# A change to a kernel

A Trainium2 kernel in raw Bass. Each change is traced through the code before it is run; then its result is given, and at the end why.

## The inputs

From the reference program:

~~~python
kernel_name = 'mk_decoder_postln_d4_seqx_r8_9a095b'
~~~

The reference program's inputs, by name, type and shape:

~~~text
x: float32 [16, 128, 128]
ctx_1024: float32 [16, 128, 128]
mask_BxSxS2_ik1: int32 [16, 128, 128]
mask_BxS2_if1: int32 [16, 128]
L0_attn_W_ih: float32 [80, 128]
L0_attn_W_hh: float32 [80, 20]
L0_attn_b_ih: float32 [80]
L0_attn_b_hh: float32 [80]
L0_attn_W_mu: float32 [3, 20]
L0_attn_b_mu: float32 [3]
L0_attn_W_sig: float32 [1, 20]
L0_attn_b_sig: float32 [1]
L0_xattn_Wq: float32 [128, 128]
L0_xattn_bq: float32 [128]
L0_xattn_Wk: float32 [128, 128]
L0_xattn_bk: float32 [128]
L0_xattn_Wv: float32 [128, 128]
L0_xattn_bv: float32 [128]
L0_xattn_Wo: float32 [128, 128]
L0_xattn_bo: float32 [128]
L0_ffn_g_info: float32 [12, 2, 128]
L0_ffn_W_qkv: float32 [128, 384]
L0_ffn_W_proj: float32 [128, 128]
L0_ffn_b_proj: float32 [128]
L1_attn_Wqkv: float32 [384, 128]
L1_attn_bqkv: float32 [384]
L1_attn_Wout: float32 [128, 128]
L1_attn_bout: float32 [128]
L1_attn_gamma: float32 [128]
L1_attn_beta: float32 [128]
L1_xattn_Wq: float32 [128, 128]
L1_xattn_bq: float32 [128]
L1_xattn_Wk: float32 [128, 128]
L1_xattn_bk: float32 [128]
L1_xattn_Wv: float32 [128, 128]
L1_xattn_bv: float32 [128]
L1_ffn_ln1_g: float32 [128]
L1_ffn_ln1_b: float32 [128]
L1_ffn_w1: float32 [512, 128]
L1_ffn_b1: float32 [512]
L1_ffn_ln2_g: float32 [512]
L1_ffn_ln2_b: float32 [512]
L1_ffn_w2: float32 [128, 512]
L1_ffn_b2: float32 [128]
L2_attn_q_w1: float32 [128, 512]
L2_attn_q_b1: float32 [512]
L2_attn_q_w2: float32 [512, 128]
L2_attn_q_b2: float32 [128]
L2_attn_k_w1: float32 [128, 512]
L2_attn_k_b1: float32 [512]
L2_attn_k_w2: float32 [512, 128]
L2_attn_k_b2: float32 [128]
L2_attn_v_w1: float32 [128, 512]
L2_attn_v_b1: float32 [512]
L2_attn_v_w2: float32 [512, 128]
L2_attn_v_b2: float32 [128]
L2_attn_proj_w: float32 [128, 128]
L2_attn_proj_b: float32 [128]
L2_xattn_Wq: float32 [128, 128]
L2_xattn_bq: float32 [128]
L2_xattn_Wk: float32 [128, 128]
L2_xattn_bk: float32 [128]
L2_xattn_Wv: float32 [128, 128]
L2_xattn_bv: float32 [128]
L2_xattn_Wo: float32 [128, 128]
L2_xattn_bo: float32 [128]
L2_ffn_ln1_g: float32 [128]
L2_ffn_ln1_b: float32 [128]
L2_ffn_w1: float32 [512, 128]
L2_ffn_b1: float32 [512]
L2_ffn_ln2_g: float32 [512]
L2_ffn_ln2_b: float32 [512]
L2_ffn_w2: float32 [128, 512]
L2_ffn_b2: float32 [128]
L3_attn_Wq: float32 [128, 128]
L3_attn_bq: float32 [128]
L3_attn_Wk: float32 [128, 8]
L3_attn_bk: float32 [8]
L3_attn_Wv: float32 [128, 8]
L3_attn_bv: float32 [8]
L3_attn_Wo: float32 [128, 128]
L3_attn_bo: float32 [128]
L3_xattn_ln_m_g: float32 [128]
L3_xattn_ln_m_b: float32 [128]
L3_xattn_ln_l_g: float32 [128]
L3_xattn_ln_l_b: float32 [128]
L3_xattn_Wq: float32 [128, 1024]
L3_xattn_Wkv: float32 [128, 2048]
L3_xattn_Wout: float32 [1024, 128]
L3_ffn_Wg: float32 [8, 128]
L3_ffn_W1: float32 [8, 512, 128]
L3_ffn_b1: float32 [8, 512]
L3_ffn_Wo: float32 [128, 256]
L3_ffn_bo: float32 [128]
~~~

## The kernel

This version passes the check below. Parts that the changes do not touch are left out, as marked.

~~~python
import math
from contextlib import ExitStack
import numpy as np
import concourse.bass as bass
from concourse import mybir
F32 = mybir.dt.float32
BF16 = mybir.dt.bfloat16
I32 = mybir.dt.int32
ACT = mybir.ActivationFunctionType
ALU = mybir.AluOpType
AXX = mybir.AxisListType.X
BATCH, TOK, DIM, HEADS = 16, 128, 128, 16
HD = DIM // HEADS
PAD = 32
GROUPS = HEADS * PAD // 128
PAIRS = BATCH // 2
LSTM_H, REG = 20, 5
# ... lines 18 to 22 left out
REG_ROWS = HEADS * REG
SCALE = 1.0 / math.sqrt(HD)
(S_LSTM, S_X0, S_REG, S_LIN, S_X1, S_FF1, S_MLP, S_SELF2, S_X2, S_FF2, S_MQA, S_LAT, S_MOE) = range(13)
# ... lines 26 to 30 left out
        self.at, end = {}, 0
# ... lines 32 to 38 left out
W_EARLY = Columns(("ih", 4 * LSTM_H), ("hh", 4 * LSTM_H), ("musig", 4), ("x0", 512), ("reg", 512),
                  ("lin", 512), ("x1", 384), ("ff1_up", FF), ("ff1_down", FF),
                  ("mlp_up", 3 * FF), ("mlp_down", 3 * FF), ("self2_out", DIM))
W_LATE = Columns(("lat_q", 1024), ("lat_k", 1024), ("lat_v", 1024), ("lat_out", 1024),
# ... lines 43 to 54 left out
CONST = Columns(("ident", 128), ("rel", 128), ("tri", 128), ("triT", 128), ("causal", 128),
                ("cos", 128), ("sin", 128), ("headmask", HEADS), ("tilemask", 4), ("foldmask", 4), ("blockmask", 128),
# ... lines 57 to 59 left out
ARENA = 11200
ATT = Columns(("kept", 512), ("x", 128), ("c", 128), ("xcT", 128), ("qT", 128), ("kT", 128),
              ("wide", 512), ("P", 2048), ("PT", 2048), ("O", 128), ("OnT", 128), ("r", 128),
              ("m", 16), ("rec", 16), ("stats", 8), ("mv", 4), ("rstd", 1), ("m2", 4),
              ("regq", REG_ROWS))
QKV_KEPT = ATT.size
KEPT_END = QKV_KEPT + PAIRS * 384
# ... lines 67 to 71 left out
assert MLP.size <= QKV_KEPT
# ... lines 73 to 81 left out
assert QKV_KEPT + FF1.size <= ARENA
FF2 = Columns(("h", 128), ("hbT", 64), ("u", FF), ("n", FF), ("nbT", FF // 2), ("xb", 128), ("r", 128), ("stats", 18),
              ("mv", 6), ("rstd", 3), ("peak", 2), ("unit", 2), ("scale", 2), ("back", 2))
assert QKV_KEPT + FF2.size <= ARENA
LIN = Columns(("xT", 128), ("e", 256), ("f", 256), ("wide", 512), ("PT", 1024), ("OT", 512), ("O", 128), ("OnT", 128),
              ("rec", 16), ("xb", 128), ("yg", 128), ("r", 128), ("stats", 12), ("mv", 4), ("rstd", 2))
LIN_AT = QKV_KEPT + 1344
# ... lines 89 to 91 left out
def decoder(nc, x_tok, x_T, ctx_tok, ctx_T, mask, mask_row, w_early, w_late, w_last, w_rest, bias, cols, rows,
            const, out, last=S_MOE):
    ctx = ExitStack()
    with ctx:
# ... lines 96 to 104 left out
        WA = sb("WA", [128, max(W_EARLY.size, W_LATE.size)])
# ... lines 106 to 112 left out
        arena = [sb(f"arena{s}", [128, ARENA]) for s in range(2)]
# ... lines 114 to 116 left out
        negrow_b = sb("negrow_b", [128, REG_ROWS], BF16)
# ... lines 118 to 131 left out
        ps = [[ctx.enter_context(nc.psum_tensor(f"ps{s}_{k}", [128, 512], F32)) for k in range(4)]
              for s in range(2)]
        ident = C[:, CONST("ident")]
        def cst(name):
            return C[:, CONST(name)]
        def heads(ap, h=4):
            return ap.rearrange("p (h k) -> p h k", h=h)
# ... lines 139 to 180 left out
        oT_sb = sem("oT_sb")
# ... lines 182 to 206 left out
        reg_q = sem("reg_q")
        side_ok = sem("side_ok")
        kept_ps = sem("kept_ps")
# ... lines 210 to 255 left out
        kept_sb = sem("kept_sb")
# ... lines 257 to 291 left out
        def v_(s, cols, name, of=0, width=None):
            return arena[s][:, cols(name, of, width)]
# ... lines 294 to 296 left out
        def stage_x(pool, sub, cols, with_ctx=None, i=None):
# ... lines 298 to 305 left out
        def rstd(pool, wait_sem, done_sem, run, i, s, cols, n=1, d=0):
            pool.wait_ge(wait_sem, nth(run, i, s + d))
            nc.gpsimd.tensor_tensor(v_(s, cols, "rstd", 0, n), v_(s, cols, "mv", 1, 2 * n - 1)[:, ::2] if n > 1
                                    else v_(s, cols, "mv", 1, 1),
                                    cst("minushalf")[:, 0:n], ALU.pow).then_inc(done_sem, 1)
# ... lines 311 to 317 left out
        def norm(dve, s, cols, dst, src, at=0):
            return nc.vector.tensor_scalar(dst, src, v_(s, cols, "mv", 2 * at, 1),
                                           v_(s, cols, "rstd", at, 1), ALU.subtract, ALU.mult)
        def norm_affine(dve, s, cols, dst, src, gamma, beta, at=0):
# ... lines 322 to 349 left out
        def transpose_x(pe, sub, i, s, cols, src="x", bank=0):
            pe.wait_ge(staged, nth(staged_run[sub], i, s))
            nc.tensor.transpose(ps[s][bank][:, 0:128], v_(s, cols, src), ident).then_inc(xT_ps, 1)
# ... lines 353 to 365 left out
        def qkT_of(s):
            a = ATT.at["qT"][0]
            return arena[s][:, a:a + 256]
# ... lines 369 to 377 left out
        def has(n):
            return 0 <= n < BATCH
        def att_steps():
            return range(-2, BATCH + 2)
        def of_run(run, n, each=1, part=None):
            return (run * BATCH + n) * each + (each if part is None else part)
        def own_heads(s):
            return arena[s][:, VAUG].rearrange("p (h d) -> p h d", h=HEADS)
# ... lines 386 to 389 left out
        def kept_of(sub, n, m):
            if sub == S_REG:
                g, q = n // 4, n % 4
                at = QKV_KEPT + 1536 * (g % 2) + 512 * m + 128 * q
                return arena[g // 2][:, at:at + 128]
            at = QKV_KEPT + 384 * (n // 2) + 128 * m
            return arena[n % 2][:, at:at + 128]
        def kept_count(sub, n, m):
            return 3 * MLP_GROUPS * kept_run[sub] + 3 * (n // MLP_SEQS) + m + 1
        def side_of(n):
            at = ATT.at["P"][0] + 1024 + 64 * n
            return arena[0][:, at:at + 64].bitcast(BF16)
        def reg_(n, name, width=128):
            return v_(n % 2, ATT, name, 0, width)
        def satt_pool(pool, sub, kind):
            st = st_run[sub]
            def wides(n):
                if kind == "kept":
                    if n == 0 and sub == S_SELF2:
                        pool.wait_ge(mlp_out, 3 * MLP_GROUPS)
                    pool.wait_ge(kept_sb, kept_count(sub, n, 0))
                    if n > 1 or sub == S_REG:
                        pool.wait_ge(oT_ps, of_run(att_run[sub], n - 2))
# ... lines 413 to 416 left out
                nc.gpsimd.tensor_tensor(heads(v_(n % 2, ATT, "P", WIDE_Q, 512)),
                                        src.unsqueeze(1).broadcast_to([128, 4, 128]),
                                        cst("tilemask").unsqueeze(2).broadcast_to([128, 4, 128]),
                                        ALU.mult).then_inc(q_wide, 1)
            def finish(n):
                pool.wait_ge(var_ok, of_run(tail_run[sub], n))
                nc.gpsimd.tensor_tensor(v_(n % 2, ATT, "rstd"), v_(n % 2, ATT, "mv", 1, 1), cst("minushalf")[:, 0:1],
                                        ALU.pow).then_inc(rstd_ok, 1)
            def side(n):
                nc.gpsimd.tensor_scalar(side_of(n), side_T[:, 1, :], cst("seqmask")[:, n:n + 1], None,
                                        ALU.mult).then_inc(side_ok, 1)
            if sub == S_REG:
# ... lines 429 to 431 left out
            for k in att_steps():
                if sub == S_MQA and has(k + 1):
                    wides(k + 1)
                if has(k - 2):
                    finish(k - 2)
                    if sub == S_X0 and k - 2 >= BATCH - 2:
                        sim_product(pool, k - BATCH)
                if sub != S_MQA and has(k + 2):
# ... lines 440 to 445 stand in the diff
            def rows(t):
                return slice(32 * t, 32 * t + 32)
            def keys_of(n):
                return kept_of(sub, n, 1) if kind == "kept" else v_(n % 2, ATT, "kT")
            def entered(n):
                if sub == S_X0:
                    pe.wait_ge(var_ok, of_run(tail_run[S_LSTM], BATCH - 2 + n))
                elif sub == S_X2 and n == 1:
                    pe.wait_ge(y_read, of_run(st_run[S_SELF2], BATCH - 2))
                elif sub == S_MQA and n == 0:
# ... lines 456 to 485 left out
            def scores(n):
                z = n % 2
                pe.wait_ge(q_wide, of_run(st, n))
                if kind == "kept":
                    pe.wait_ge(kept_sb, kept_count(sub, n, 1))
                    if n == 1:
                        pe.wait_ge(kept_sb, kept_count(sub, BATCH - 1, 2))
                else:
                    pe.wait_ge(v_sb, of_run(a, n))
                if sub == S_REG:
                    pe.wait_ge(reg_Tsb, n + 1)
                if n == 0:
                    if sub == S_REG:
                        pe.wait_ge(kept_sb, kept_count(S_REG, 4, 2))
                        pe.wait_ge(y_read, of_run(st_run[S_X0], BATCH - 1))
                    if sub == S_X2:
                        pe.wait_ge(y_read, of_run(st_run[S_SELF2], BATCH - 1))
                elif n == 1:
# ... lines 504 to 517 left out
                if mask_kind == "sides":
                    pe.wait_ge(side_ok, n + 1)
                    for t in ORDER:
                        nc.tensor.matmul(heads(ps[z][t][:, :]), side_T[rows(t), 0, :],
                                         side_of(n)[rows(t), :].unsqueeze(1).broadcast_to([32, 4, 128]), start=False,
                                         stop=True, skip_group_check=True).then_inc(s_ps, 1)
                elif mask_kind is not None:
                    for t in ORDER:
                        r = (maskadd[:, n:n + 1, :].broadcast_to([128, 4, 128])
                             if mask_kind == "full" else causal_b[:, :].unsqueeze(1).broadcast_to([128, 4, 128]))
                        nc.tensor.matmul(heads(ps[z][t][:, :]), ident_b[:, :], r, start=False, stop=True,
# ... lines 529 to 534 stand in the diff
                s = n % 2
                for t in T_ORDER:
                    nc.tensor.matmul(ps[s][t][:, :], keys_of(n)[rows(t), :], v_(s, ATT, "P", WIDE_Q, 512)[rows(t), :],
                                     start=True, stop=False, skip_group_check=True)
                if mask_kind == "sides":
                    for t in T_ORDER:
                        nc.tensor.matmul(heads(ps[s][t][:, :]), side_of(n)[rows(t), :],
                                         side_T[rows(t), 0, :].unsqueeze(1).broadcast_to([32, 4, 128]), start=False,
                                         stop=False, skip_group_check=True)
                elif mask_kind is not None:
                    l = causal_b[:, :] if mask_kind == "causal" else maskadd[:, n, :]
                    for t in T_ORDER:
                        nc.tensor.matmul(heads(ps[s][t][:, :]), l,
                                         ident_b[:, :].unsqueeze(1).broadcast_to([128, 4, 128]), start=False,
# ... lines 549 to 571 left out
            def heads_T(n):
                s = n % 2
                pe.wait_ge(oT_sb, of_run(a, n))
# ... lines 575 to 578 left out
            def turned(n):
                pe.wait_ge(o_sb, of_run(a, n))
                to = ps[(n + 1) % 2][0][:, 256:384]
                if sub != S_REG:
# ... lines 583 to 586 left out
                nc.tensor.matmul(to, reg_(n, "wide")[0:REG_ROWS, :], cst("regsel")[0:REG_ROWS, :], start=False, stop=True,
                                 skip_group_check=True).then_inc(on_ps, 1)
            def output(n):
# ... lines 590 to 593 left out
                mm = add_bias(y, bias_name, 384, 128) if bias_name else add_bias(y, "reg_out" if sub == S_REG else "self2_out")
                mm.then_inc(y_ps, 1)
            def reg_scores(n):
                pe.wait_ge(side_ok, n + 1)
                pe.wait_ge(reg_q, n // 4 + 1)
                bank = ps[n % 2][1][0:REG_ROWS, 0:128]
                nc.tensor.matmul(bank, reg_rows[:, REG_ROWS * n:REG_ROWS * n + REG_ROWS], keys_of(n), start=True, stop=False,
# ... lines 601 to 606 stand in the diff
                                    ident[0:REG_ROWS, 0:REG_ROWS]).then_inc(reg_T, 1)
            def reg_values(n):
                pe.wait_ge(v_sb, of_run(a, n))
                return nc.tensor.matmul(ps[(n - 1) % 2][1][0:REG_ROWS, 256:384], reg_(n, "c", REG_ROWS),
                                        own_heads(n % 2)[:, :, 0:HD], start=True, stop=True, skip_group_check=True)
            early = T_ORDER if sub == S_MQA else T_ORDER[:2]
            for k in att_steps():
# ... lines 614 to 616 left out
                if sub == S_REG and has(k + 1):
# ... lines 618 to 622 left out
                if sub == S_X0 and k == BATCH - 1:
# ... lines 624 to 638 left out
                if has(k + 2):
                    front_qk(k + 2)
                if sub == S_REG and k + 1 < BATCH:
                    if has(k + 1):
                        mm = reg_values(k + 1)
# ... lines 644 to 649 stand in the diff
                    heads_T(k)
                if has(k + 2):
                    front_v(k + 2)
                if has(k - 1):
                    output(k - 1)
                if sub == S_X0 and k == BATCH - 1:
# ... lines 656 to 658 left out
        def satt_act(act, sub, kind):
            a, st = att_run[sub], st_run[sub]
            for k in att_steps():
                s, n = k % 2, k + 2
                if has(k):
                    act.wait_ge(mT_ps, of_run(st, k))
                    nc.scalar.copy(m_rows[s][:, :], ps[(k + 1) % 2][2][:, 0:128]).then_inc(mT_sb, 1)
                if sub == S_REG and has(k + 1):
                    act.wait_ge(reg_T, k + 2)
                    nc.scalar.copy(reg_(k + 1, "c", REG_ROWS), ps[(k + 1) % 2][1][:, 128:128 + REG_ROWS]).then_inc(reg_Tsb, 1)
# ... lines 669 to 675 left out
                if has(k - 1):
                    act.wait_ge(on_ps, of_run(a, k - 1))
                    nc.scalar.copy(v_((k - 1) % 2, ATT, "OnT"), ps[s][0][:, 256:384]).then_inc(on_sb, 1)
                if sub == S_X0 and k == BATCH - 1:
                    sim_turned(act, 1, ps[0][3])
                if has(n) and kind != "kept":
                    nc.scalar.copy(v_(s, ATT, "xcT"), x_part(sub, n)).then_inc(xT_sb, 1)
                if has(k):
                    act.wait_ge(oT_ps, of_run(a, k))
                    nc.scalar.copy(v_(s, ATT, "P", OT, 512), ps[s][2][:, :]).then_inc(oT_sb, 1)
                if has(n):
                    if kind == "kept":
                        act.wait_ge(kept_sb, kept_count(sub, n, 2))
                        v = kept_of(sub, n, 2)
                    else:
                        if sub != S_MQA:
                            act.wait_ge(qkv_ps, of_run(qkv_run[sub], n, 2, 2 if n == 0 else 1))
                            nc.scalar.copy(qkT_of(s), ps[s][1][:, 0:256]).then_inc(qk_sb, 1)
                        act.wait_ge(qkv_ps, of_run(qkv_run[sub], n, 2, 2))
                        if has(k - 1):
# ... lines 696 to 706 stand in the diff
                    sim_squared(act, 0, ps[0][2])
        def satt_dve(dve, sub, kind):
            a, st = att_run[sub], st_run[sub]
            def rope(n):
                z = n % 2
                dve.wait_ge(qkv_ps, of_run(qkv_run[sub], n, 2, 1))
                qk, turn = qkT_of(z), v_(z, ATT, "P", TURN, 256)
                for dst, at, table in ((qk, 0, "cos"), (turn, 256, "sin")):
                    nc.vector.tensor_tensor(heads(dst, 2), heads(ps[z][1][:, at:at + 256], 2),
                                            cst(table).unsqueeze(1).broadcast_to([128, 2, 128]), ALU.mult)
                dve.drain()
                nc.vector.tensor_tensor(qk, qk, turn, ALU.add).then_inc(qk_sb, 1)
            def maxima(n, of, to):
                z = n % 2
                for m in range(of, to):
                    t = ORDER[m]
                    dve.wait_ge(s_ps, of_run(a, n, GROUPS, m + 1))
                    nc.vector.tensor_reduce(v_(z, ATT, "m", 4 * t, 4), heads(ps[z][t][:, :]), AXX, ALU.max)
            def cut_up(n):
                m = heads(v_(n % 2, ATT, "m"))
                cut = m_cols[n % 2][:, :].rearrange("p (t c) -> p t c", c=PAD)
                dve.drain()
                nc.vector.tensor_copy(cut[:, :, 0:4], m)
                dve.drain()
                nc.vector.tensor_tensor(cut[:, :, 4:8], m, cut[:, :, 0:4], ALU.subtract).then_inc(m_cut, 1)
            def divided(n):
# ... lines 733 to 738 left out
                to, each = v_(z, ATT, "O").rearrange("p (h d) -> p h d", d=HD), rec.unsqueeze(2).broadcast_to([128, HEADS, HD])
                if sub == S_REG:
                    nc.vector.scalar_tensor_tensor(to, o[:, :, 0:HD], cst("regscale"), each, ALU.mult,
# ... lines 742 to 755 left out
            def reg_masked(n):
                m2 = v_(n % 2, ATT, "m2")
                nc.vector.reciprocal(m2[0:REG_ROWS, 3:4], m2[0:REG_ROWS, 1:2])
                dve.drain()
                nc.vector.scalar_tensor_tensor(reg_(n, "wide")[0:REG_ROWS, :], ps[(n - 1) % 2][1][0:REG_ROWS, 256:384],
                                               m2[0:REG_ROWS, 3:4], cst("blockmask")[0:REG_ROWS, :], ALU.mult,
                                               ALU.mult).then_inc(reg_om, 1)
            def reg_max(n):
                m2 = v_(n % 2, ATT, "m2")
                nc.vector.tensor_reduce(m2[0:REG_ROWS, 2:3], ps[n % 2][1][0:REG_ROWS, 0:128], AXX, ALU.max)
# ... lines 766 to 773 stand in the diff
                    divided(k - 1)
                if sub == S_X0 and k == BATCH:
                    sim_norms(dve, 0)
                if has(k - 2):
                    added(k - 2)
                if has(k + 1):
                    maxima(k + 1, 0, 2)
                if sub == S_X0 and k == BATCH + 1:
                    sim_norms(dve, 1)
                if has(k - 2):
# ... lines 784 to 789 stand in the diff
                        reg_masked(k + 1)
                    if has(k + 2):
                        reg_max(k + 2)
        xt_run = {S_X0: 0, S_X1: 1, S_X2: 2, S_MQA: 3, S_LAT: 4}
        staged_run = {S_LSTM: 0, S_X1: 1}
        att_run = {S_X0: 0, S_REG: 1, S_SELF2: 2, S_X2: 3, S_MQA: 4}
        qkv_run = {S_X0: 0, S_X2: 1, S_MQA: 2}
        qk_run = {S_X0: 0, S_X2: 1, S_MQA: 2}
        st_run = {S_X0: 0, S_REG: 1, S_SELF2: 2, S_X2: 3, S_MQA: 4}
        kept_run = {S_REG: 0, S_SELF2: 1}
        mid_run = {S_LSTM: 0, S_LAT: 1}
        tail_run = {S_LSTM: 0, S_X0: 1, S_REG: 2, S_X1: 3, S_SELF2: 4, S_X2: 5,
                    S_MQA: 6, S_LAT: 7, S_MOE: 8}
        def name_cols(name, of=0, width=None):
            c = W_EARLY if name in W_EARLY.at else W_REST if name in W_REST.at else W_LATE
            return c(name, of, width)
        def loads(sp):
            sp.dma_start(bias_cols[:, :], bias).then_inc(bias_in, 16)
            sp.dma_start(WA[:, 0:164], w_early[:, 0:164]).then_inc(first_in, 16)
# ... lines 809 to 815 left out
            sp.dma_start(WA[:, W_EARLY("ff1_up", 0, 2 * FF)], w_early[:, W_EARLY("ff1_up", 0, 2 * FF)]).then_inc(loaded, 16)
# ... lines 817 to 819 left out
            sp.dma_start(arena[1][:, 0:2048].bitcast(I32), mask).then_inc(mask_in, 16)
            sp.dma_start(arena[1][0:1, 2048:4096].bitcast(I32), mask_row).then_inc(mask_in, 16)
# ... lines 822 to 825 left out
            a, b = 164, W_EARLY.at["ff1_up"][0]
            sp.dma_start(WA[:, a:b], w_early[:, a:b]).then_inc(rest_in, 16)
            a = W_EARLY.at["mlp_up"][0]
            sp.dma_start(WA[:, a:W_EARLY.size], w_early[:, a:]).then_inc(rest_in, 16)
# ... lines 830 to 833 left out
        def W_of(name, of=0, width=None):
            return (WA if name in W_EARLY.at or name in W_LATE.at else WB)[:, name_cols(name, of, width)]
# ... lines 836 to 849 left out
        def start_dve(dve):
# ... lines 851 to 872 left out
            nc.vector.tensor_copy(causal_b[:, :], cst("causal"))
            nc.vector.tensor_copy(pick_b[:, :, :], cst("foldmask").unsqueeze(2).broadcast_to([128, 4, 128]))
            nc.vector.tensor_copy(negrow_b[:, :], cst("second").broadcast_to([128, REG_ROWS]))
# ... lines 876 to 882 left out
        def mean_dve(dve, n):
# ... lines 884 to 891 left out
            elif n == 2:
                dve.wait_ge(w_mean, 1)
                nc.vector.tensor_scalar(mean, ps[1][1][:, 0:4], 1.0 / (DIM * FF), 1e-5, ALU.mult, ALU.max)
            elif n == 3:
# ... lines 896 to 898 left out
        ones_f = arena[0][:, KEPT_END:KEPT_END + 128]
        bias_cols = arena[1][:, 4096:4096 + BIAS_COLS]
        bias_parts = arena[1][:, 4352:4352 + (3 * BIAS_COLS + 1) // 2].bitcast(BF16)[:, 0:3 * BIAS_COLS].rearrange(
            "p (k n) -> p k n", k=3)
        gsq = arena[1][:, 8192:8320]
        abs_out = arena[1][:, 8320:8320 + FF]
        sim_all = arena[0][:, KEPT_END + 128:KEPT_END + 640].rearrange("p (a b h) -> p a b h", a=2, b=BATCH)
        pos4 = arena[0][:, KEPT_END + 640:KEPT_END + 704].rearrange("p (a b) -> p a b", a=4)
        sides = arena[0][:, KEPT_END + 704:KEPT_END + 960].rearrange("p (s t c) -> p s t c", s=2, t=4)
        side_T = arena[0][:, KEPT_END + 960:KEPT_END + 1088].bitcast(BF16).rearrange("p (s q) -> p s q", s=2)
        reg_rows = arena[1][:, KEPT_END:KEPT_END + BATCH * REG_ROWS]
        sim_y = arena[1][:, KEPT_END + 1280:KEPT_END + 1536]
        sim_z = arena[1][:, KEPT_END + 1536:KEPT_END + 1792]
        def start_pool(pool):
# ... lines 913 to 923 left out
            m32, m32_row = arena[1][:, 0:2048].bitcast(I32), arena[1][0:1, 2048:4096].bitcast(I32)
# ... lines 925 to 933 left out
            nc.gpsimd.tensor_tensor(small[:, 32:48], small[:, 16:32], cst("minushalf"), ALU.pow)
# ... lines 935 to 937 left out
            nc.gpsimd.tensor_tensor(g3, g3, small[:, 32:48].unsqueeze(2).broadcast_to([128, HEADS, HD]), ALU.mult)
# ... lines 939 to 959 left out
            for s in range(2):
                gap()
                nc.gpsimd.memset(arena[s][:, VAUG], 0.0)
                pool.drain()
                nc.gpsimd.memset(arena[s][:, VAUG].rearrange("p (h d) -> p h d", h=HEADS)[:, :, HD:HD + 1], 1.0)
# ... lines 965 to 974 left out
        ms_all = arena[1][0:BATCH, 8832:9344].rearrange("p (t n) -> p t n", n=4)
        scan_t = arena[1][0:BATCH, 9344:10112].rearrange("p (n t) -> p n t", n=6)
        FOLD_FROM = 96
        fold_beta = arena[0][:, 4096:4096 + FF]
        fold_sums = ps[1][1]
        def ff1_down(t):
            return WA[:, W_EARLY("ff1_down", 128 * t, 128)]
# ... lines 982 to 1010 left out
        def lstm_pe(pe):
            pe.wait_ge(bias_rows, 48)
            pe.wait_ge(const_b, 1)
            def bank(half, gt):
# ... lines 1015 to 1020 left out
            def inputs(it, half, gt):
                xs = xT_all[:, :, bass.ds(it * STEPS + half * HALF, HALF)].rearrange("p b t -> p t b")
                o = bank(half % 2, gt)
# ... lines 1024 to 1034 left out
            for g in range(TOK):
# ... lines 1036 to 1038 left out
                for gt in range(4):
                    mm = nc.tensor.matmul(bank(k // HALF, gt)[:, k % HALF, :], W_of(*weights("hh", gt)), h,
# ... lines 1041 to 1047 left out
                elif HALF <= k < HALF + 4 and it + 1 < TOK // STEPS:
# ... lines 1049 to 1073 left out
        def lstm_dve(dve):
# ... lines 1075 to 1093 left out
            nc.vector.tensor_tensor(z, ms_bank[0:BATCH, :].rearrange("p (t n) -> p t n", n=4),
                                    R[0:BATCH, ROWS("mu_b")].unsqueeze(1).broadcast_to([BATCH, TOK, 4]), ALU.add)
# ... lines 1096 to 1100 left out
            nc.vector.tensor_tensor(scan_t[:, 2, :], scan_t[:, 2, :], cst("step")[0:BATCH, :], ALU.mult)
# ... lines 1102 to 1136 left out
        def pos_act(act):
            def front(i, d):
                for s in range(2):
# ... lines 1140 to 1142 left out
                    nc.scalar.activation(v_(s, ATT, "P", 0, 128), cst("rel"), ACT.Square,
# ... lines 1144 to 1147 left out
            def body(i, ahead):
# ... lines 1149 to 1152 left out
                for s in range(2):
                    act.wait_ge(pos_T, nth(0, i, s))
                    nc.scalar.copy(v_(s, ATT, "PT", 0, 128), ps[s][0][:, 0:128]).then_inc(pos_T_sb, 1)
# ... lines 1156 to 1168 left out
        def pos_dve(dve):
            def front(i, d):
                for s in range(2):
                    dve.wait_ge(pos_w, nth(0, i, s + d))
                    nc.vector.tensor_tensor(v_(s, ATT, "P", 128, 128), v_(s, ATT, "P", 0, 128), cst("tri"),
# ... lines 1174 to 1189 left out
                    tail_norm(dve, tail_run[S_LSTM], i, s, ATT)
            pairs(dve, front, body)
        all_done = 2 + BATCH
        def sim_xT(g):
            return xT_all[:, 4 * g:4 * g + 4, :].rearrange("p b t -> p (b t)")
# ... lines 1195 to 1201 stand in the diff
            for q in range(4):
                mm = nc.tensor.transpose(bank[:, 128 * q:128 * q + 128], x_all[:, 4 * g + q, :], ident)
            mm.then_inc(group_T, 1)
        def sim_query(pe, g, bank):
            pe.wait_ge(group_T_sb, g + 1)
            for q in range(4):
# ... lines 1208 to 1255 stand in the diff
        def sim_squared(act, g, bank):
            act.wait_ge(sim_q, g + 1)
            if g > 1:
                act.wait_ge(sim_n2, g - 1)
# ... lines 1260 to 1271 stand in the diff
                                     sim_all[:, 0, 8 * h:8 * h + 8, :].rearrange("p b h -> p (b h)"),
                                     ACT.Sqrt).then_inc(sim_root_ok, 1)
            sim_turned(act, 2, ps[0][3])
# ... lines 1275 to 1287 stand in the diff
                pool.wait_ge(sim_mid_dot, g - 1)
# ... lines 1289 to 1305 stand in the diff
                                    sim_(g, "sq").rearrange("p (h d) -> p h d", d=HD), AXX, ALU.add).then_inc(sim_n2, 1)
        def sim_dve(dve):
            def dots(g):
                dve.wait_ge(sim_dot, g + 1)
                nc.vector.tensor_reduce(sim_all[:, 1, 4 * g:4 * g + 4, :].rearrange("p b h -> p (b h)"),
# ... lines 1311 to 1337 left out
            nc.vector.tensor_scalar(sim, sim, 1.0 / HEADS, None, ALU.mult).then_inc(sim_mid, 1)
            dve.wait_ge(sim_rows, 1)
            nc.vector.tensor_reduce(small[0:16, 64:65], sim_bank[0:16, REG:TOK], AXX, ALU.max)
            nc.vector.tensor_reduce(small[0:16, 65:66], sim_bank[0:16, REG:TOK], AXX, ALU.min)
# ... lines 1342 to 1359 left out
            notreg = cst("notreg")
# ... lines 1361 to 1370 left out
            for side in range(2):
                nc.vector.tensor_copy(sides[:, side, :, :],
                                           pos4[:, 2 * side:2 * side + 2, :].rearrange("p a b -> p (a b)").unsqueeze(1)
                                           .broadcast_to([128, 4, 32]))
# ... lines 1375 to 1396 left out
        def wide_pe(pe):
# ... lines 1398 to 1402 left out
            def front_qkv(i, d):
                for s in range(2):
                    pe.wait_ge(xT_sb, nth(xt_run[S_X1], i, s + d))
                    xT, cT, bank = v_(s, ATT, "xcT"), v_(s, ATT, "c"), ps[s][1]
                    for k, src in ((0, xT), (1, cT)):
                        nc.tensor.matmul(bank[:, 128 * k:128 * k + 128], WA[:, W_EARLY("x1", 128 * k, 128)], src,
                                         start=True, stop=False, skip_group_check=True)
                        nc.tensor.matmul(bank[:, 128 * k:128 * k + 128], bias3[:, BIAS("x1", 128 * k, 128)], ones3,
                                         start=False, stop=True, skip_group_check=True)
                    nc.tensor.matmul(bank[:, 256:384], cT, WA[:, W_EARLY("x1", 256, 128)], start=True, stop=False,
                                     skip_group_check=True)
                    add_bias(bank[:, 256:384], "x1", 256, 128).then_inc(w_qk, 1)
            def body(i, ahead):
                for s in range(2):
                    pe.wait_ge(w_qk_sb, nth(0, i, s))
                    bank = ps[s][2][:, 0:128]
                    nc.tensor.matmul(bank, v_(s, ATT, "wide", 0, 128), v_(s, ATT, "wide", 128, 128), start=True,
                                     stop=False, skip_group_check=True)
                    nc.tensor.matmul(bank, ones_b[:, :], x_at(mrow, i, s),
# ... lines 1422 to 1437 left out
        def wide_act(act):
            def front_x(i, d):
                for s in range(2):
                    act.wait_ge(xT_ps, nth(xt_run[S_X1], i, s + d))
                    nc.scalar.copy(v_(s, ATT, "xcT", 0, 128), ps[s][2][:, 0:128]).then_inc(xT_sb, 1)
            def front_qkv(i, d):
                for s in range(2):
                    act.wait_ge(w_qk, nth(0, i, s + d))
                    nc.scalar.copy(v_(s, ATT, "wide", 0, 384), ps[s][1][:, 0:384]).then_inc(w_qk_sb, 1)
            def body(i, ahead):
# ... lines 1448 to 1451 left out
                for s in range(2):
                    act.wait_ge(w_T, nth(0, i, s))
                    nc.scalar.copy(v_(s, ATT, "PT", 0, 128), ps[s][3][:, 0:128]).then_inc(w_Tsb, 1)
# ... lines 1455 to 1482 left out
        def f1_(n, name, of=0, width=None):
            c = FF1(name, of, width)
            return arena[n % 2][:, QKV_KEPT + c.start:QKV_KEPT + c.stop]
# ... lines 1486 to 1489 left out
        def ff1_pool(pool):
# ... lines 1491 to 1494 left out
            for k in f1_steps():
# ... lines 1496 to 1499 left out
                nc.gpsimd.tensor_tensor(f1_(k, "rstd", 0, taken), f1_(k, "mv", 1, 2 * taken - 1)[:, ::2],
                                        cst("minushalf")[:, 0:taken], ALU.pow).then_inc(f_rstd, 1)
                if 0 <= k + 1 < BATCH:
                    with_bias(k + 1)
        def ff1_pe(pe):
# ... lines 1505 to 1509 left out
            def up(n):
                pe.wait_ge(f_xnT_sb, n + 1)
                o = ps[n % 2][0][:, :]
                nc.tensor.matmul(o, f1_(n, "xnT"), WA[:, W_EARLY("ff1_up")], start=True, stop=False,
# ... lines 1514 to 1537 left out
        def ff1_act(act):
            for k in f1_steps():
                if 0 <= k < BATCH:
                    act.wait_ge(f_uT, k + 1)
                    nc.scalar.copy(f1_(k, "uT"), ps[k % 2][1][:, :]).then_inc(f_uT_sb, 1)
# ... lines 1543 to 1592 left out
        def f2_(n, name, of=0, width=None):
            c = FF2(name, of, width)
            return arena[n % 2][:, QKV_KEPT + c.start:QKV_KEPT + c.stop]
# ... lines 1596 to 1601 left out
        def ff2_pool(pool):
            for k in f2_steps():
                if k < BATCH + F2_R:
                    taken = 1 if k < 0 else 2 if k < F2_R else 3
                    pool.wait_ge(f_var, LIN_STEPS + F1_STEPS + f2_count(k))
                    nc.gpsimd.tensor_tensor(f2_(k, "rstd", 0, taken), f2_(k, "mv", 1, 2 * taken - 1)[:, ::2],
                                            cst("minushalf")[:, 0:taken], ALU.pow).then_inc(f_rstd, 1)
# ... lines 1609 to 1739 left out
        def lin_(n, name, of=0, width=None):
            c = LIN(name, of, width)
            return arena[n % 2][:, LIN_AT + c.start:LIN_AT + c.stop]
        def lin_PT(t):
            c = LIN("PT", 512 * (t % 2), 512)
            return arena[t // 2][:, LIN_AT + c.start:LIN_AT + c.stop]
        def lin_V(n):
            return arena[n % 2][:, VAUG].rearrange("p (h d) -> p h d", h=HEADS)
# ... lines 1748 to 1755 left out
        def lin_pool(pool):
            for k in lin_steps():
                n = k + 1
                if seq(n):
                    pool.wait_ge(lin_f, n + 1)
                    nc.gpsimd.tensor_tensor(heads(lin_(n, "wide")),
                                            lin_(n, "f", 0, 128).unsqueeze(1).broadcast_to([128, 4, 128]),
                                            cst("tilemask").unsqueeze(2).broadcast_to([128, 4, 128]),
# ... lines 1764 to 1769 left out
                if a < b:
                    pool.wait_ge(f_var, lin_count(k))
                    nc.gpsimd.tensor_tensor(lin_(k, "rstd", a, b - a), lin_(k, "mv", 2 * a + 1, 2 * (b - a) - 1)[:, ::2],
                                            cst("minushalf")[:, 0:b - a], ALU.pow).then_inc(f_rstd, 1)
# ... lines 1774 to 1855 left out
        def lin_act(act):
# ... lines 1857 to 1859 left out
            for k in lin_steps():
# ... lines 1861 to 1863 left out
                if seq(n):
                    act.wait_ge(lin_xT, n + 1)
                    nc.scalar.copy(lin_(n, "xT"), oT_bank[:, 0:128]).then_inc(lin_xT_sb, 1)
# ... lines 1867 to 1873 left out
                if seq(k):
                    act.wait_ge(lin_oT, k + 1)
                    nc.scalar.copy(lin_(k, "OT"), oT_bank[:, :]).then_inc(lin_oT_sb, 1)
                if seq(n):
                    nc.scalar.copy(lin_V(n)[:, :, 0:HD], qkv_bank[:, 256:384].rearrange("p (h d) -> p h d",
                                                                                        h=HEADS)).then_inc(lin_v, 1)
                n = k - 1
                if seq(n):
                    act.wait_ge(lin_on, n + 1)
                    nc.scalar.copy(lin_(n, "OnT"), x_bank[:, 0:128]).then_inc(lin_on_sb, 1)
# ... lines 1884 to 1945 left out
        def mlp_pe(pe):
# ... lines 1947 to 1960 left out
            def down(g):
                for m in range(3):
                    pe.wait_ge(mlp_act, 12 * g + 4 * m + 4)
                    if g > 0:
                        pe.wait_ge(kept_sb, kept_count(S_SELF2, MLP_SEQS * (g - 1), m))
                    bank = down_banks[m]
# ... lines 1967 to 1986 left out
        def mlp_act_(act):
            def front(g):
                act.wait_ge(group_T, MLP_GROUPS + g + 1)
                nc.scalar.copy(mlp_xT_of(g), xT_bank[:, :]).then_inc(group_T_sb, 1)
# ... lines 1991 to 2001 left out
        def mlp_dve(dve):
            for g in range(MLP_GROUPS):
                for m in range(3):
                    dve.wait_ge(mlp_out, 3 * g + m + 1)
                    bank = down_banks[m][:, :].rearrange("p (i s t) -> p i s t", s=2, t=128)
# ... lines 2007 to 2015 left out
                    dve.sem_inc(kept_sb, 1)
# ... lines 2017 to 2072 left out
        def lat_pe(pe):
# ... lines 2074 to 2093 left out
            def vectors(i, s, d, k, c):
                z = (s + d) % 2
                nc.tensor.matmul(chunk_bank(f"v{k}{c}")[:, :], v_(z, LAT, "nT", 128 * k, 128),
                                 WA[:, W_LATE("lat_v", 512 * c, 512)], start=True, stop=True).then_inc(l_v, 1)
# ... lines 2098 to 2213 left out
        def lat_act(act):
# ... lines 2215 to 2230 left out
            def turned(i, s, u):
                for x in range(2):
                    act.wait_ge(l_T, nth(0, i, s, 8, 2 * u + x + 1))
                    nc.scalar.copy(PT_of(s, u, x), score_bank(u, x)[:, :]).then_inc(l_Tsb, 1)
            def output(i, s, d, hf):
                z = (s + d) % 2
                act.wait_ge(l_o, nth(0, i, s + d, 2, hf + 1))
                nc.scalar.copy(v_(z, LAT, "O", 512 * hf, 512), half_bank(2 * hf)[:, :]).then_inc(l_osb, 1)
# ... lines 2239 to 2446 left out
        def moe_act(act):
            def turned(n):
                act.wait_ge(group_T, 2 * MLP_GROUPS + n - 2)
                nc.scalar.copy(xT_of(n)[0:DIM - 1, :], ex_bank[0:DIM - 1, 0:128]).then_inc(group_T_sb, 1)
# ... lines 2451 to 2454 left out
            def sums_T(n):
                act.wait_ge(acc_T, n + 1)
                nc.scalar.copy(moe_("accT", n, 256), ey_bank[:, 0:256]).then_inc(acc_Tsb, 1)
            act.wait_ge(exp_cut, 1)
            act.wait_ge(group_T, 2 * MLP_GROUPS + 1)
            nc.scalar.copy(moe_xT[0:DIM - 1, 0:512], ex_bank[0:DIM - 1, :]).then_inc(group_T_sb, 1)
# ... lines 2461 to 2607 left out
        def _(sp):
            loads(sp)
            if on(S_LAT):
                sp.wait_ge(seq_done, all_done + BATCH * S_SELF2)
                sp.dma_start(WA[:, 0:W_LATE.size], w_late).then_inc(late_in, 16)
# ... lines 2613 to 2857 left out
~~~

## The check

Each version is built for the chip and then run in the instruction-level simulator with its race detector on. The run must end, and the outputs must be finite and agree with the reference within bounds. A version can fail by a data race, a semaphore race, a deadlock, NaN or inf, wrong values, a read of memory that it has not written, or a refusal by the build. The simulator fills memory that was never written with NaN and refuses most reads of bytes that still belong to an earlier tile. The race detector takes semaphore waits and drains, with what follows from them, as order. Queue order serves between TensorE's matmuls and transposes, except in the row-tile case below; on another engine it does not order a compute instruction's write after an earlier compute instruction's read, whatever the distance. It also counts as data races, when nothing orders them, two engines on one PSUM bank and 32-partition quadrant, reads included; two matmuls from different row tiles of one tiling mode into one bank and quadrant; and two Pool instructions in which different Q7 cores both read or both write the same 16 partitions, the cores being counted from each operand's start partition. A wait on an engine's compute instruction covers its earlier compute instructions. Most reads of SBUF or PSUM bytes last written under another tensor's name are refused, padding included.

## Change 1, to the kernel above

~~~diff
--- before.py
+++ after.py
@@ -440,6 +440,8 @@
                     wides(k + 2)
                 if sub == S_REG and has(k + 4):
                     side(k + 4)
+                if sub == S_REG and k in (0, 1):
+                    reg_queries(pool, k + 2)
         def satt_pe(pe, sub, kind, W, name, bias_name, mask_kind, out_w=384, out_name=None):
             out_name = out_name or name
             a, st = att_run[sub], st_run[sub]
@@ -529,6 +531,8 @@
                                          skip_group_check=True).then_inc(s_ps, 1)
             def maxima_T(n):
                 pe.wait_ge(m_cut, of_run(st, n))
+                if sub == S_REG and n == 0:
+                    pe.wait_ge(kept_sb, kept_count(S_REG, BATCH - 1, 2))
                 nc.tensor.matmul(ps[(n + 1) % 2][2][:, 0:128], m_cols[n % 2][:, :], ident_b[:, :], start=True,
                                  stop=True, skip_group_check=True).then_inc(mT_ps, 1)
             def scores_T(n):
@@ -601,6 +605,14 @@
                                  skip_group_check=True)
                 return nc.tensor.matmul(bank, negrow_b[0:32, :], side_of(n)[0:32, :], start=False, stop=True,
                                         skip_group_check=True)
+            def reg_keep(k):
+                if k == -2:
+                    for m in range(2):
+                        keep_pe(pe, 2, m)
+                elif k == -1:
+                    keep_pe(pe, 2, 2)
+                    for m in range(3):
+                        keep_pe(pe, 3, m)
             def reg_turn(n):
                 pe.wait_ge(reg_e, n + 1)
                 nc.tensor.transpose(ps[n % 2][1][:, 128:128 + REG_ROWS], reg_(n, "x")[0:REG_ROWS, :],
@@ -644,6 +656,7 @@
                     if has(k + 2):
                         mm = reg_scores(k + 2)
                     mm.then_inc(reg_ps, 1)
+                    reg_keep(k)
                 if sub == S_X0 and k == BATCH - 2:
                     sim_turn(pe, 0, ps[0][1])
                 if has(k):
@@ -696,11 +709,18 @@
                             act.wait_ge(y_ps, of_run(tail_run[sub], k - 1))
                         v = v_part(sub, n)
                     nc.scalar.copy(own_heads(s)[:, :, 0:HD], v.rearrange("p (h d) -> p h d", h=HEADS)).then_inc(v_sb, 1)
+                if sub == S_REG and k == -1:
+                    keep_act(act, 2, 2)
+                    for m in range(3):
+                        keep_act(act, 3, m)
                 if sub == S_REG and has(n):
                     act.wait_ge(reg_m, n + 1)
                     nc.scalar.activation(reg_(n, "x")[0:REG_ROWS, :], ps[n % 2][1][0:REG_ROWS, 0:128], ACT.Exp,
                                          bias=reg_(n, "m2", 1)[0:REG_ROWS, :], scale=SCALE,
                                          accum_out=v_(s, ATT, "m2", 1, 1)[0:REG_ROWS, :]).then_inc(reg_e, 1)
+                if sub == S_REG and k == -2:
+                    for m in range(2):
+                        keep_act(act, 2, m)
                 if sub == S_X0 and k == BATCH - 2:
                     sim_turned(act, 0, ps[0][1])
                 if sub == S_X0 and k == BATCH - 1:
@@ -766,8 +786,6 @@
                 dve.drain()
                 nc.vector.tensor_scalar(m2[0:REG_ROWS, 0:1], m2[0:REG_ROWS, 2:3], -SCALE, None, ALU.mult).then_inc(reg_m, 1)
             for k in att_steps():
-                if has(k):
-                    cut_up(k)
                 if sub == S_MQA and has(k + 1):
                     rope(k + 1)
                 if has(k - 1):
@@ -784,6 +802,7 @@
                     normed(k - 2)
                 if has(k + 1):
                     maxima(k + 1, 2, 4)
+                    cut_up(k + 1)
                 if sub == S_REG and k + 1 < BATCH:
                     dve.wait_ge(reg_ps, k + 3)
                     if has(k + 1):
@@ -1195,7 +1214,8 @@
         def sim_(g, name):
             at = {"sq": ATT.at["P"][0] + 1024, "q": ATT.at["P"][0] + 1536, "dot": ATT.at["wide"][0]}[name]
             return arena[g % 2][:, at:at + 512]
-        kept_bank = (ps[1][1], ps[1][2])
+        def kept_bank(c):
+            return (ps[1][1], ps[1][2])[c % 2] if c < 6 else (ps[1][2], ps[1][3])[c % 2]
         sim_bank = ps[1][3]
         def sim_turn(pe, g, bank):
             pe.wait_ge(seq_done, ready(S_REG, 4 * g + 3))
@@ -1208,48 +1228,42 @@
                 mm = nc.tensor.matmul(bank[:, 128 * q:128 * q + 128], sim_xT(g)[:, 128 * q:128 * q + 128],
                                       WA[:, W_EARLY("reg", 0, 128)], start=True, stop=True, skip_group_check=True)
             mm.then_inc(sim_q, 1)
+        def keep_pe(pe, g, m):
+            c = 3 * g + m
+            if c == 0:
+                pe.wait_ge(oT_sb, of_run(att_run[S_X0], BATCH - 1))
+            if c > 1:
+                pe.wait_ge(kept_sb, c - 1)
+            bank = kept_bank(c)
+            if m < 2:
+                mm = nc.tensor.matmul(bank[:, :], WA[:, W_EARLY("reg", 128 * m, 128)], sim_xT(g), start=True, stop=True)
+            else:
+                for q in range(4):
+                    mm = nc.tensor.matmul(bank[:, 128 * q:128 * q + 128], sim_xT(g)[:, 128 * q:128 * q + 128],
+                                          WA[:, W_EARLY("reg", 256, 128)], start=True, stop=True, skip_group_check=True)
+            mm.then_inc(kept_ps, 1)
         def sim_pe(pe):
-            def keep(g, m):
-                c = 3 * g + m
-                if c == 0:
-                    pe.wait_ge(oT_sb, of_run(att_run[S_X0], BATCH - 1))
-                if c > 1:
-                    pe.wait_ge(kept_sb, c - 1)
-                bank = kept_bank[c % 2]
-                if m < 2:
-                    mm = nc.tensor.matmul(bank[:, :], WA[:, W_EARLY("reg", 128 * m, 128)], sim_xT(g), start=True, stop=True)
-                else:
-                    for q in range(4):
-                        mm = nc.tensor.matmul(bank[:, 128 * q:128 * q + 128], sim_xT(g)[:, 128 * q:128 * q + 128],
-                                              WA[:, W_EARLY("reg", 256, 128)], start=True, stop=True, skip_group_check=True)
-                mm.then_inc(kept_ps, 1)
             pe.wait_ge(sim_copy, 1)
             sim_query(pe, 2, ps[0][2])
             for m in range(3):
-                keep(0, m)
+                keep_pe(pe, 0, m)
             sim_turn(pe, 3, ps[0][3])
             pe.wait_ge(sim_copy, 2)
             sim_query(pe, 3, ps[0][1])
             for m in range(3):
-                keep(1, m)
+                keep_pe(pe, 1, m)
             pe.wait_ge(sim_mid, 1)
             nc.tensor.transpose(sim_bank[0:16, 0:128], small[:, 48:64], ident).then_inc(sim_rows, 1)
-            keep(2, 0)
             pe.wait_ge(sim_mid, 2)
             nc.tensor.transpose(sim_bank[0:2, 128:144], small[0:16, 64:66], ident[0:16, 0:16]).then_inc(sim_rows, 1)
-            keep(2, 1)
             pe.wait_ge(sim_mid, 3)
             nc.tensor.matmul(sim_bank[:, 144:146], ones_f[0:2, :], small[0:2, 68:70], start=True, stop=True,
                              skip_group_check=True).then_inc(sim_rows, 1)
-            keep(2, 2)
-            keep(3, 0)
-            keep(3, 1)
             pe.wait_ge(sim_mid, 4)
             for side in range(2):
                 mm = nc.tensor.transpose(sim_bank[:, 256 + 128 * side:384 + 128 * side],
                                          sides[:, side, :, :].rearrange("p t c -> p (t c)"), ident)
             mm.then_inc(sim_rows, 1)
-            keep(3, 2)
         def sim_turned(act, g, bank):
             act.wait_ge(group_T, g + 1)
             nc.scalar.copy(sim_xT(g), bank[:, :]).then_inc(group_T_sb, 1)
@@ -1260,12 +1274,12 @@
                 act.wait_ge(sim_dot, g - 1)
             nc.scalar.activation(sim_(g, "sq"), bank[:, :], ACT.Square).then_inc(sim_sq, 1)
             nc.scalar.copy(sim_(g, "q"), bank[:, :]).then_inc(sim_copy, 1)
+        def keep_act(act, g, m):
+            c = 3 * g + m
+            act.wait_ge(kept_ps, c + 1)
+            at = QKV_KEPT + 1536 * (g % 2) + 512 * m
+            nc.scalar.copy(arena[g // 2][:, at:at + 512], kept_bank(c)[:, :]).then_inc(kept_sb, 1)
         def sim_act(act):
-            def keep(g, m):
-                c = 3 * g + m
-                act.wait_ge(kept_ps, c + 1)
-                at = QKV_KEPT + 1536 * (g % 2) + 512 * m
-                nc.scalar.copy(arena[g // 2][:, at:at + 512], kept_bank[c % 2][:, :]).then_inc(kept_sb, 1)
             def root(h):
                 act.wait_ge(sim_n2, 2 * h + 2)
                 nc.scalar.activation(sim_y[:, 128 * h:128 * h + 128],
@@ -1275,13 +1289,13 @@
             sim_squared(act, 1, ps[0][1])
             sim_squared(act, 2, ps[0][2])
             for m in range(3):
-                keep(0, m)
+                keep_act(act, 0, m)
             root(0)
             sim_turned(act, 3, ps[0][3])
             sim_squared(act, 3, ps[0][1])
             root(1)
-            for c in range(3, 12):
-                keep(c // 3, c % 3)
+            for m in range(3):
+                keep_act(act, 1, m)
         def sim_product(pool, g):
             pool.wait_ge(sim_copy, g + 1)
             if g > 1:
@@ -1289,17 +1303,19 @@
             nc.gpsimd.tensor_tensor(heads(sim_(g, "dot")), heads(sim_(g, "q")),
                                     R[:, ROWS("g_query")].unsqueeze(1).broadcast_to([128, 4, 128]),
                                     ALU.mult).then_inc(sim_dot, 1)
+        def reg_queries(pool, g):
+            pool.wait_ge(kept_sb, 3 * g + 1)
+            q = arena[g // 2][:, QKV_KEPT + 1536 * (g % 2):QKV_KEPT + 1536 * (g % 2) + 512]
+            nc.gpsimd.tensor_tensor(
+                reg_rows[:, 4 * REG_ROWS * g:4 * REG_ROWS * (g + 1)].rearrange("p (b h r) -> p b h r", b=4, h=HEADS),
+                heads(q)[:, :, 0:REG].unsqueeze(2).broadcast_to([128, 4, HEADS, REG]),
+                cst("headmask").unsqueeze(1).unsqueeze(3).broadcast_to([128, 4, HEADS, REG]),
+                ALU.mult).then_inc(reg_q, 1)
         def sim_pool(pool):
             sim_product(pool, 2)
             sim_product(pool, 3)
-            for g in range(4):
-                pool.wait_ge(kept_sb, 3 * g + 1)
-                q = arena[g // 2][:, QKV_KEPT + 1536 * (g % 2):QKV_KEPT + 1536 * (g % 2) + 512]
-                nc.gpsimd.tensor_tensor(
-                    reg_rows[:, 4 * REG_ROWS * g:4 * REG_ROWS * (g + 1)].rearrange("p (b h r) -> p b h r", b=4, h=HEADS),
-                    heads(q)[:, :, 0:REG].unsqueeze(2).broadcast_to([128, 4, HEADS, REG]),
-                    cst("headmask").unsqueeze(1).unsqueeze(3).broadcast_to([128, 4, HEADS, REG]),
-                    ALU.mult).then_inc(reg_q, 1)
+            for g in range(2):
+                reg_queries(pool, g)
         def sim_norms(dve, g):
             dve.wait_ge(sim_sq, g + 1)
             nc.vector.tensor_reduce(sim_all[:, 0, 4 * g:4 * g + 4, :].rearrange("p b h -> p (b h)"),
~~~

### Trace

**Step 1. The hunks in order.**
- `satt_pool`: in S_REG, `reg_queries(pool, k + 2)` at k = 0 and 1 (kept_sb, reg_rows, reg_q).
- `maxima_T`: at S_REG n = 0, a new wait on kept_sb for `kept_count(S_REG, 15, 2)`.
- `reg_keep(k)` is new on PE: chunks (2,0), (2,1) at k = -2; (2,2), (3,0..2) at k = -1. It is called after `reg_ps` is incremented.
- `satt_act`: `keep_act` for the same chunks, before the Exp at k = -1 and after it at k = -2.
- `satt_dve`: `cut_up(k)` at the head of the step becomes `cut_up(k + 1)` after `maxima(k + 1, 2, 4)` (m, m_cols, m_cut).
- `kept_bank`: a function. c < 6 uses ps[1][1], ps[1][2]; c >= 6 uses ps[1][2], ps[1][3].
- `keep_pe` is hoisted with its waits; six `keep` calls leave `sim_pe`.
- `keep_act` is hoisted; `sim_act` stops at c = 5.
- `reg_queries` is hoisted; `sim_pool` does only g = 0, 1.

**Step 2. Queries on Pool.** Group g waits `kept_sb, 3 * g + 1`: 1, 4, 7, 10. At k = 0, g = 2 waits 7; at k = 1, g = 3 waits 10. PE reads group 2 first in `reg_scores(8)` at k = 6, which waits `reg_q, n // 4 + 1` = 3, and group 3 at k = 10 with 4. The writes land in reg_rows columns 640 to 1279, short of sim_y at +1280. These reads have their producers.

**Step 3. Is the new wait in `maxima_T` satisfiable?** `kept_count(S_REG, 15, 2)` = 3*3 + 2 + 1 = 12, given four sequences per group. PE emits c = 8..11 at k = -1, ACT copies them at its k = -1, and `maxima_T(0)` comes at k = 0. ACT's wait for c = 8 is `kept_ps` 9, which needs PE through `reg_scores(1)`. That needs `reg_turn(0)` (reg_e 1, ACT k = -2), `scores(0)` (kept_sb 6, reg_Tsb 1) and `reg_values(0)` (v_sb for sequence 0, ACT k = -2). At k = -2 PE increments `reg_ps` before `reg_keep`, so DVE can produce reg_m and ACT's Exp(0) can run ahead of its keeps. PE's c = 8..11 wait for kept_sb 7, 8, 9, 10, each supplied in ACT order. No cycle shows among the printed waits.

**Step 4. The moved `cut_up`.** For n = 0 it runs at k = -1, for n = 7 at k = 6, for n = 15 at k = 14, so all sixteen m_cut increments remain in order. It writes m_cols[n % 2], last read by `maxima_T(n - 2)`. Could that matmul still be reading? `maxima(n, 2, 4)` directly before waits `s_ps` of `scores(n)`, which PE issues after `maxima_T(n - 2)`; a wait on an engine's compute instruction covers its earlier compute instructions. The opening `dve.drain()` covers the reduced maxima. Only `reg_masked` and `reg_max` have lost their place ahead of the next m_cut. They read ps[k % 2][1]; `reg_turn(k + 2)` follows through reg_m and reg_e, and `scores(k + 2)` through reg_Tsb. This move holds.

**Step 5. Chunk c = 7 into ps[1][3], the bank named `sim_bank`.** Before it, PE executes `reg_scores(0)`, which waits `side_ok, n + 1` = 1. `side(0)` reads side_T, which must already be taken from the transposed sides in sim_bank. The copy itself and the wait at lines 429 to 431 are left out, but the data dependence needs them ahead of side_ok. Nothing printed contradicts the order.

**Step 6. Chunk c = 6 into ps[1][2].** Trace who last used each bank:
- c = 3: ps[1][2]; c = 4: ps[1][1]; c = 5: `(ps[1][1], ps[1][2])[5 % 2]` = ps[1][2].
- c = 6: `(ps[1][2], ps[1][3])[6 % 2]` = ps[1][2].

Thus adjacent chunks 5 and 6 share a bank. The wait is `pe.wait_ge(kept_sb, c - 1)` = 5, meaning c = 0..4 are copied. The reader of c = 5 is `nc.scalar.copy(arena[1 // 2][:, at:at + 512], kept_bank(c)[:, :])`, the increment to 6. The wait of 5 does not cover it. With the old alternation c = 6 followed c = 4 in ps[1][1], and 5 was the exact count.

**Step 7. Does another wait reach the copy of c = 5 before PE writes c = 6 at k = -2?** `reg_scores(0)` waits side_ok 1 and reg_q 1. Pool reaches `side(0)` after `sim_pool`, whose last wait is now `kept_sb` 4 (g = 1). Formerly g = 3 demanded 10 there; that ordering left with the moved loop. The sim_mid and sim_rows exchange is between DVE and PE; ACT's printed part in it ends with `root(1)`, which precedes `keep_act(act, 1, 0)`, so it orders nothing after it. `scores(0)` does wait `kept_count(S_REG, 4, 2)` = 6, and `reg_turn(0)` waits reg_e 1, which follows c = 5 on ACT. Both are at k = -1, one step after `reg_keep(-2)`.

The other waits at k = -2 that might help lie in lines 614 to 638 and 456 to 485, left out. For n = 0 the printed waits do not need kept_sb 6, and the existing one sits in `scores`.

**Step 8. What the overlap means.** The matmul of c = 6 writes all 128 partitions and 512 columns of ps[1][2] while ACT may be reading them for c = 5. The Trainium skill's PSUM page says a TensorE write and a ScalarE read of one bank and quadrant at once raise a collision and that the chip does not arbitrate. Between these two engines the check takes only semaphores and drains as order, so elapsed time through the sim_mid exchange does not help.

**Step 9. The rest of the banks.** c = 7 waits kept_sb 6, after c = 5. c = 8 reuses ps[1][2] with kept_sb 7 (c = 6 copied). c = 9 reuses ps[1][3] with 8, c = 10 with 9, c = 11 with 10: all exact. `reg_scores(1)` writes ps[1][1] at k = -1, after reg_e 1, hence after c = 4's copy. `maxima_T(0)` writes ps[1][2] after 12. Only the seam between the two bank pairs is off by one.

**Step 10. Weighing.** No deadlock and no unwritten read was found. The single fault is the write of c = 6 against ACT's read of c = 5 in ps[1][2], where the wait reaches 5 and 6 is needed. It would be reported as a data race at the first PE step of S_REG, before any wrong value could reach an output. The remaining doubt is an unseen wait at k = -2 or in the Pool prologue of S_REG.

Verdict before the run: it fails with a data race (chance of passing: 17 in 100).

### Result

The version failed with a data race.

~~~text
PsumBankConflict: PSUM bank conflict (core 0): PE WRITE(ps1_2) and the earlier Activation READ(ps1_2) both use PSUM bank 6, partitions 0-31, and nothing orders them: the earlier instruction is Activation instruction #637 and engine PE is only synchronized with Activation instructions through #636.
Prior Instruction I-14180 : ACT TensorCopy wait:S[kept_ps]>=6 out=[dt.float32@arena0_set+8833:[[11200, 128], [1, 512]]] in=[dt.float32@ps1_2_set:[[512, 128], [1, 512]]]  update:S[kept_sb]++1
Current Instruction I-4252 :  PE Matmult wait:S[kept_sb]>=5 out=[dt.float32@ps1_2_set:[[512, 128], [1, 512]]] in=[dt.float32@xT_all_set+1024:[[2048, 128], [1, 512]], dt.float32@WA_set+676:[[8456, 128], [1, 128]]] start_tensor_calc=True stop_tensor_calc=True tile_size=(128, 128) tile_position=(0, 0)  update:S[kept_ps]++1
~~~

## Trying a fix

Step 6 found this fault: Activation instruction #637 copies c = 5 out of ps1_2 after `kept_ps` 6, while the Matmult of c = 6 waits only `kept_sb` 5, synchronized through #636. The repair tried here supplies count 6 for that chunk; the other chunks' counts are exact.

~~~diff
--- before.py
+++ after.py
@@ -1234,5 +1234,5 @@
                 pe.wait_ge(oT_sb, of_run(att_run[S_X0], BATCH - 1))
             if c > 1:
-                pe.wait_ge(kept_sb, c - 1)
+                pe.wait_ge(kept_sb, c if c == 6 else c - 1)
             bank = kept_bank(c)
             if m < 2:
~~~

At c = 6 PE now waits for the sixth copy, the one that reads ps[1][2], before overwriting that bank. ACT makes that copy in `sim_act` after `kept_ps` 6, which PE has already raised, so no cycle arises. Doubt remains over hazards hidden by the first one: c = 7 in `sim_bank`, the shorter Pool prologue, and the earlier `cut_up` beside left-out waits. The printed orders favour a pass. Chance of passing: 77 in 100.

The patched version passed the check.

The run confirms that count 6 for c = 6 closes the race, and no hidden fault shows in the check; the patched version was not run on a chip. This cures the fault. It gives up the overlap of c = 6 with the copy of c = 5. Swapping the second pair in `kept_bank` is another place. "the other chunks' counts are exact" is false for c = 7: no earlier chunk used ps[1][3].

## Why change 1 failed

Before the change, `kept_bank[c % 2]` alternated two banks throughout, so neighbouring chunks never met and `c - 1` always covered the bank's last reader. The Trainium skill's PSUM page says colliding reads mostly return wrong data, so a chip is exposed too; whether the two would overlap in time there was not run.

The trace in hindsight. Step 6 decided it: "The wait of 5 does not cover it." Steps 7 and 10 left open a wait among the left-out lines at k = -2 or in the Pool prologue; the message settles that none reaches the copy of c = 5. Step 9's "all exact" holds for c = 8 to 11. Step 5's order for ps[1][3] and step 9's order of `reg_scores(1)` after `reg_e` 1 lean on left-out lines. In the patched version c = 7 is still the first chunk to take ps[1][3], and the pass shows that the check finds both orders sufficient.

To carry over. When a rotation over two PSUM banks switches to another pair midway, list the bank of each chunk across the seam and compare the last reader of each reused bank with the semaphore count waited for, since a wait of c - 1 assumes that neighbouring chunks never share a bank.
